# Gated per-token attention across heads, then a normalised gated feed-forward layer

A Trainium2 kernel in raw Bass, and a series of changes to it. Each change is traced through the code, then its result is given.

The kernel handles 2048 tokens in eight chunks of 256, and each engine runs its own program of a prologue, two unrolled steps, a `Fori` loop and unrolled last steps. TensorE computes the K, Q, V, output and feed-forward layers from high and low float32r parts, the head-by-head scores of each token and the attention products. ScalarE evacuates PSUM and takes the exponentials, VectorE does statistics, softmax and residuals, and GpSimd does the powers, low context parts, the output and feed-forward bias adds and 6 of the 16 octets of `spread`. The sync queue moves rows between HBM and SBUF and rearranges `q_t`, `k_t`, V and the attention output. Buffers are single and reused every chunk, and explicit semaphores with counts per chunk order the writes and reads between engines and queues.

## The inputs

The reference program's inputs, by name, type and shape:

~~~text
x: float32 [4, 512, 512]
ctx_2048: float32 [4, 512, 512]
g_xattn: float32 [1]
g_ffn: float32 [1]
L0_xattn_Wq: float32 [512, 512]
L0_xattn_bq: float32 [512]
L0_xattn_Wk: float32 [512, 512]
L0_xattn_bk: float32 [512]
L0_xattn_Wv: float32 [512, 512]
L0_xattn_bv: float32 [512]
L0_xattn_Wo: float32 [512, 512]
L0_xattn_bo: float32 [512]
L0_ffn_weight: float32 [512, 512]
L0_ffn_scale_weight: float32 [512]
L0_ffn_bias: float32 [512]
~~~

## The kernel

This version passes the check below.

~~~python
from contextlib import ExitStack
import concourse.bass as bass
from concourse import mybir
F32 = mybir.dt.float32
F32R = mybir.dt.float32r
ALU = mybir.AluOpType
ACT = mybir.ActivationFunctionType
AXIS_X = mybir.AxisListType.X
P = 128
B, S, D = 4, 512, 512
H, HD = 16, 32
KC = D // P
QH = P // HD
TILES = 2
TOK = TILES * P
CHUNKS = B * S // TOK
PER_B = S // TOK
OCT = 8
OCTS = P // OCT
PAIRS = OCT // 2
HT = H * TILES
BANK = 512
OCTS_A_BANK = BANK // (2 * HT)
POOL_OCTS = 6
EPS = 1e-5
HI, LO = 0, 1
DMA = 16
MOVES = TILES * QH
WARM = (18, 6, 0, 4, 4, 6)
SLOTS = 3
def reached(engine, semaphore, value):
    if not (isinstance(value, int) and value <= 0):
        engine.wait_ge(semaphore, value)
def gated_attention_kernel(nc, x, ctx_t, g_attn, g_ffn, wq_t, bq, wk_t, bk, wv_t, bv, wo_t, bo,
                           wf_t, scale, bf, v_scratch, out):
    stack = ExitStack()
    with stack:
        def sb(name, shape, dt=F32):
            return stack.enter_context(nc.sbuf_tensor(name, shape, dt))
        def psum(name):
            return stack.enter_context(nc.psum_tensor(name, [P, BANK], F32))
        def sem(name):
            return stack.enter_context(nc.semaphore(name))
        weights = {n: sb(f"{n}_parts", [P, 2, KC, D], F32R) for n in ("wv", "wq", "wk", "wo", "wf")}
        ident = sb("ident", [P, P])
        same_token = sb("same_token", [P, OCT])
        bq_col, bk_col = sb("bq_col", [P, KC]), sb("bk_col", [P, KC])
        bv_row, bo_row, bf_row = sb("bv_row", [P, D]), sb("bo_row", [P, D]), sb("bf_row", [P, D])
        gates = sb("gates", [P, 2])
        tanh_g = sb("tanh_g", [P, 2])
        minus_half = sb("minus_half", [P, TILES])
        x_norm = sb("x_norm", [P, TILES, D])
        x_res = sb("x_res", [P, TILES, D])
        stats = [sb(f"stats{i}", [P, TILES, 6]) for i in (1, 2)]
        moments = [sb(f"moments{i}", [P, TILES, 2]) for i in (1, 2)]
        var_eps = [sb(f"var_eps{i}", [P, TILES]) for i in (1, 2)]
        rstd = [sb(f"rstd{i}", [P, TILES]) for i in (1, 2)]
        ctx_raw = sb("ctx_raw", [P, KC, TOK])
        ctx_parts = sb("ctx_parts", [P, 2, KC, TOK], F32R)
        xa_parts = sb("xa_parts", [P, 2, KC, TOK], F32R)
        x2_parts = sb("x2_parts", [P, 2, KC, TOK], F32R)
        q_t, k_t = sb("q_t", [P, KC, TOK]), sb("k_t", [P, KC, TOK])
        v_or_norm = sb("v_or_norm", [P, TILES, D])
        v_rows = x2_norm = v_or_norm
        q_pad = sb("q_pad", [P, H, TILES, P])
        k_keys = sb("k_keys", [P, H, P])
        v_keys = sb("v_keys", [P, TILES * OCTS, HD])
        turned = sb("turned", [P, OCTS, 2, H, 2])
        peak = sb("peak", [P, OCTS, 2])
        probs = sb("probs", [P, OCTS, 2, H])
        total = sb("total", [P, OCTS, 2])
        inv_total = sb("inv_total", [P, OCTS, 2])
        probs_t = sb("probs_t", [P, OCTS, HT])
        spread = sb("spread", [P, OCTS, HT, OCT])
        attn_cols = sb("attn_cols", [P // 2, H, P])
        late = sb("late", [P, 2, TOK * KC])
        attn_t = late[:, 0].rearrange("p (k n) -> p k n", k=KC)
        x2 = late[:, 1].rearrange("p (t n) -> p t n", t=TILES)
        spread_flat = spread[:].rearrange("p o h t -> p (o h t)").rearrange("p (s w) -> p s w", s=2)
        w_raw = [w.rearrange("p (k n) -> p k n", k=KC) for w in (
            spread_flat[:, 0], spread_flat[:, 1], late[:].rearrange("p a n -> p (a n)"))]
        scale_row = x_res[:, 0, :]
        acc = [psum(f"acc{i}") for i in range(2)]
        turn_ps = [psum(f"turn_ps{i}") for i in range(2)]
        score_ps = [psum(f"score_ps{i}") for i in range(2)]
        attn_ps = [psum(f"attn_ps{i}") for i in range(2)]
        biases_in, bv_in, consts_in = sem("biases_in"), sem("bv_in"), sem("consts_in")
        w_in = [[sem(f"w_in{i}_{j}") for j in range(2)] for i in range(SLOTS)]
        x_in, res_in, ctx_in = sem("x_in"), sem("res_in"), sem("ctx_in")
        q_moved, k_moved = sem("q_moved"), sem("k_moved")
        a_moved = [sem(f"a_moved{t}") for t in range(TILES)]
        v_saved, v_in = sem("v_saved"), sem("v_in")
        y_saved = [sem(f"y_saved{t}") for t in range(TILES)]
        sp_passed, dve_passed = sem("sp_passed"), sem("dve_passed")
        zeroed, consts_made, gates_done, rows_scaled = (
            sem("zeroed"), sem("consts_made"), sem("gates_done"), sem("rows_scaled"))
        w_scaled, w_hi, w_lo = sem("w_scaled"), sem("w_hi"), sem("w_lo")
        v_mm, q_mm, k_mm, o_mm, f_mm = (sem(n) for n in ("v_mm", "q_mm", "k_mm", "o_mm", "f_mm"))
        score_mm, attn_mm, x1_turned, x2_turned = (
            sem(n) for n in ("score_mm", "attn_mm", "x1_turned", "x2_turned"))
        v_out, q_out, k_out, o_out, f_out, a_out = (
            sem(n) for n in ("v_out", "q_out", "k_out", "o_out", "f_out", "a_out"))
        x1_hi, x1_lo, x2_hi, x2_lo, ctx_hi, ctx_lo, at_hi, at_lo = (
            sem(n) for n in ("x1_hi", "x1_lo", "x2_hi", "x2_lo", "ctx_hi", "ctx_lo", "at_hi", "at_lo"))
        s_turned, s_peak, s_sub, s_exp, s_total, s_inv, s_probs, s_back = (
            sem(n) for n in ("s_turned", "s_peak", "s_sub", "s_exp", "s_total", "s_inv", "s_probs", "s_back"))
        spread_dve, spread_pool = sem("spread_dve"), sem("spread_pool")
        n_stats = [sem(f"n{i}_stats") for i in (1, 2)]
        n_aggr = [sem(f"n{i}_aggr") for i in (1, 2)]
        n_eps = [sem(f"n{i}_eps") for i in (1, 2)]
        n_rstd = [sem(f"n{i}_rstd") for i in (1, 2)]
        n_done = [sem(f"n{i}_done") for i in (1, 2)]
        res_biased, x2_biased = sem("res_biased"), sem("x2_biased")
        x_rows = x.rearrange("b s d -> (b s) d")
        out_rows = out.rearrange("b s d -> (b s) d")
        def tiles_of(rows, c):
            return rows[bass.ds(c * TOK, TOK), :].rearrange("(t p) n -> p t n", p=P)
        def pieces(w):
            return w.rearrange("(k p) n -> p k n", p=P)
        W_ORDER = [("wk", wk_t, 0, 1), ("wq", wq_t, 1, 1), ("wv", wv_t, 2, 1), ("wo", wo_t, 0, 2), ("wf", wf_t, 2, 2)]
        def half(w, j):
            return w[:, :, D // 2 * j:D // 2 * (j + 1)]
        block = stack.enter_context(nc.Block())
        def steps(engine, step, ahead=2):
            step(0)
            step(1)
            with engine.Fori(2, CHUNKS - ahead) as i:
                step(i)
            for i in range(CHUNKS - ahead, CHUNKS + 1):
                step(i)
        def exists(c):
            return not isinstance(c, int) or 0 <= c < CHUNKS
        def first(c):
            return isinstance(c, int) and c == 0
        def final(c):
            return isinstance(c, int) and c == CHUNKS - 1
        def late_f(c):
            return isinstance(c, int) and c == CHUNKS - 3
        @block.sync
        def _(sp):
            def load_x(c):
                reached(sp, x1_turned, TILES * c)
                sp.sem_inc(sp_passed, 1)
                sp.dma_start(x_norm[:], tiles_of(x_rows, c)).then_inc(x_in, DMA)
            def load_res(c):
                reached(sp, o_out, TILES * c)
                sp.sem_inc(sp_passed, 1)
                sp.dma_start(x_res[:], tiles_of(x_rows, c)).then_inc(res_in, DMA)
            def load_ctx(c):
                reached(sp, ctx_lo, c)
                sp.sem_inc(sp_passed, 1)
                sp.dma_start(ctx_raw[:], ctx_t[:, bass.ds(c * TOK, TOK)].rearrange(
                    "(k p) n -> p k n", p=P)).then_inc(ctx_in, DMA)
            def move_q(c):
                sp.wait_ge(q_out, KC * (c + 1))
                sp.sem_inc(sp_passed, 1)
                reached(sp, score_mm, 2 * c)
                for t in range(TILES):
                    for q in range(QH):
                        sp.dma_start(
                            q_pad[HD * t:HD * (t + 1), q::QH, t, :],
                            q_t[HD * q:HD * (q + 1), :, P * t:P * (t + 1)]).then_inc(q_moved, DMA)
            def move_k(c):
                sp.wait_ge(k_out, KC * (c + 1))
                sp.sem_inc(sp_passed, 1)
                reached(sp, score_mm, 2 * c)
                for t in range(TILES):
                    for q in range(QH):
                        sp.dma_start(
                            k_keys[HD * t:HD * (t + 1), q::QH, :],
                            k_t[HD * q:HD * (q + 1), :, P * t:P * (t + 1)]).then_inc(k_moved, DMA)
            def save_v(c):
                sp.wait_ge(v_out, TILES * (c + 1))
                sp.sem_inc(sp_passed, 1)
                for t in range(TILES):
                    sp.dma_start(v_scratch[bass.ds(c * TOK + P * t, P), :].rearrange("(n s) e -> s n e", s=2),
                                 v_rows[:, t, :]).then_inc(v_saved, DMA)
            def load_v(c):
                sp.wait_ge(v_saved, TILES * DMA * (c + 1))
                reached(sp, attn_mm, 2 * c)
                sp.sem_inc(sp_passed, 1)
                sp.dma_start(v_keys[:], v_scratch[bass.ds(c * TOK, TOK), :].rearrange(
                    "(o t) (g d) -> (t g) o d", t=OCT, d=HD)).then_inc(v_in, DMA)
            def move_attn(c):
                sp.wait_ge(a_out, 4 * (c + 1))
                sp.sem_inc(sp_passed, 1)
                reached(sp, at_lo, TILES * c)
                for t in range(TILES):
                    for q in range(QH):
                        sp.dma_start(
                            attn_t[HD * q:HD * (q + 1), :, P * t:P * (t + 1)],
                            attn_cols[HD * t:HD * (t + 1), q::QH, :]).then_inc(a_moved[t], DMA)
            def save_y(c):
                for t in range(TILES):
                    sp.wait_ge(f_out, TILES * c + t + 1)
                    sp.sem_inc(sp_passed, 1)
                    sp.dma_start(out_rows[bass.ds(c * TOK + P * t, P), :], x2[:, t, :]).then_inc(y_saved[t], DMA)
            def load_w(n, j):
                _, w, slot, count = W_ORDER[n]
                if count > 1:
                    sp.wait_ge(w_lo, 2 * (slot + 1))
                sp.dma_start(half(w_raw[slot], j), half(pieces(w), j)).then_inc(w_in[slot][j], DMA)
            load_ctx(0)
            load_w(0, 0)
            load_x(0)
            load_w(0, 1)
            for col, dram in ((bk_col, bk), (bq_col, bq)):
                sp.dma_start(col[:], dram).then_inc(biases_in, DMA)
            for n in (1, 2):
                for j in range(2):
                    load_w(n, j)
            sp.dma_start(bv_row[:], bv.partition_broadcast(P)).then_inc(bv_in, DMA)
            load_x(1)
            load_ctx(1)
            load_w(3, 0)
            load_w(3, 1)
            sp.wait_ge(zeroed, 2)
            move_k(0)
            move_q(0)
            save_v(0)
            load_w(4, 0)
            load_w(4, 1)
            sp.dma_start(scale_row, scale.partition_broadcast(P)).then_inc(consts_in, DMA)
            for n_gate, dram in enumerate((g_attn, g_ffn)):
                sp.dma_start(gates[:, n_gate:n_gate + 1], dram.partition_broadcast(P)).then_inc(consts_in, DMA)
            for row, dram in ((bo_row, bo), (bf_row, bf)):
                sp.dma_start(row[:], dram.partition_broadcast(P)).then_inc(consts_in, DMA)
            load_v(0)
            load_x(2)
            def sync_step(i):
                if late_f(i - 2):
                    save_y(i - 2)
                if exists(i) and not first(i) and not final(i):
                    load_res(i)
                if exists(i + 2):
                    load_ctx(i + 2)
                if exists(i + 1):
                    move_k(i + 1)
                    if first(i):
                        sp.wait_ge(w_scaled, 2)
                        load_res(i)
                    move_q(i + 1)
                if first(i):
                    sp.wait_ge(w_lo, 2 * len(W_ORDER))
                if exists(i):
                    move_attn(i)
                if final(i):
                    load_res(i)
                if exists(i + 1):
                    save_v(i + 1)
                if exists(i - 1) and not late_f(i - 1):
                    save_y(i - 1)
                if exists(i + 1):
                    load_v(i + 1)
                if exists(i + 3):
                    load_x(i + 3)
            steps(sp, sync_step, ahead=3)
            sp.wait_ge(v_saved, TILES * DMA * CHUNKS)
            for t in range(TILES):
                sp.wait_ge(y_saved[t], DMA * CHUNKS)
        @block.tensor
        def _(pe):
            def bank_free(user, c, b):
                if user in ("v", "o", "f"):
                    pe.wait_ge({"v": v_out, "o": o_out, "f": f_out}[user], TILES * c + b + 1)
                elif user:
                    pe.wait_ge({"q": q_out, "k": k_out}[user], KC * c + 2 * (b + 1))
            def product(dst, left, right, halfway=None):
                terms = [(k, a, b) for k in range(KC) for a, b in ((HI, HI), (HI, LO), (LO, HI))]
                for n, (k, a, b) in enumerate(terms):
                    if halfway and n == len(terms) // 2:
                        halfway()
                    last = pe.matmul(dst, left(a, k), right(b, k), start=(n == 0), stop=(n == len(terms) - 1))
                return last
            def rows_layer(parts, w, done, ready, halfway=None):
                for t in range(TILES):
                    ready(t)
                    product(acc[t][:], lambda a, k: parts[:, a, k, P * t:P * (t + 1)],
                            lambda b, k: weights[w][:, b, k, :],
                            halfway if t == 0 else None).then_inc(done, 1)
            def cols_layer(w, parts, done, prev, prev_c, w_ready=None, between=None):
                for b in range(2):
                    if w_ready:
                        pe.wait_ge(w_lo, w_ready + b)
                    bank_free(prev, prev_c, b)
                    for m in (2 * b, 2 * b + 1):
                        if between and m == KC - 1:
                            between()
                        last = product(acc[b][:, TOK * (m % 2):TOK * (m % 2 + 1)],
                                       lambda a, k: weights[w][:, a, k, P * m:P * (m + 1)],
                                       lambda c, k: parts[:, c, k, :])
                    last.then_inc(done, 1)
            def turn(src, done, t):
                for k in range(KC):
                    last = pe.transpose(turn_ps[t][:, P * k:P * (k + 1)], src[:, t, P * k:P * (k + 1)], ident[:])
                last.then_inc(done, 1)
            def turn_x1(c, prev):
                for t in range(TILES):
                    pe.wait_ge(n_done[0], TILES * c + t + 1)
                    prev(t)
                    turn(x_norm, x1_turned, t)
            def turn_x2(c, prev, tiles=range(TILES)):
                for t in tiles:
                    pe.wait_ge(n_done[1], TILES * c + t + 1)
                    prev(t)
                    turn(x2_norm, x2_turned, t)
            def x1_read(c):
                return lambda t: pe.wait_ge(x1_lo, TILES * c + t + 1)
            def x2_read(c):
                return lambda t: pe.wait_ge(x2_lo, TILES * c + t + 1)
            def v_layer(c):
                rows_layer(ctx_parts, "wv", v_mm, lambda t: bank_free("q", c, t))
            def q_layer(c, w_ready=None):
                pe.wait_ge(x1_lo, TILES * (c + 1))
                cols_layer("wq", xa_parts, q_mm, "k", c, w_ready)
            def k_layer(c, prev, prev_c, w_ready=None, between=None):
                pe.wait_ge(ctx_lo, c + 1)
                cols_layer("wk", ctx_parts, k_mm, prev, prev_c, w_ready, between)
            def o_layer(c, prev, prev_c):
                def ready(t):
                    pe.wait_ge(at_lo, TILES * c + t + 1)
                    bank_free(prev, prev_c, t)
                rows_layer(xa_parts, "wo", o_mm, ready)
            def f_layer(c, prev, prev_c, halfway=None):
                def ready(t):
                    pe.wait_ge(x2_lo, TILES * c + t + 1)
                    bank_free(prev, prev_c, t)
                rows_layer(x2_parts, "wf", f_mm, ready, halfway)
            def score(c):
                pe.wait_ge(q_moved, DMA * MOVES * (c + 1))
                pe.wait_ge(k_moved, DMA * MOVES * (c + 1))
                for b in range(2):
                    reached(pe, s_turned, 2 * c if isinstance(c, int) and c == 0 else 2 * c - 1 + b)
                    for o in range(OCTS_A_BANK):
                        for pair in range(PAIRS):
                            n = PAIRS * (OCTS_A_BANK * b + o) + pair
                            last = pe.matmul(
                                score_ps[b][HD * pair:HD * (pair + 1), 2 * HT * o:2 * HT * (o + 1)],
                                k_keys[:].rearrange("p g (s n) -> p (g s) n", s=2)[:, :, n],
                                q_pad[:].rearrange("p h t (s n) -> p s (h t) n", s=2)[:, :, :, n],
                                start=True, stop=True)
                    last.then_inc(score_mm, 1)
            def attend(c):
                pe.wait_ge(v_in, DMA * (c + 1))
                pe.wait_ge(spread_dve, c + 1)
                pe.wait_ge(spread_pool, c + 1)
                half = OCTS // 2
                for b in range(2):
                    reached(pe, a_out, 4 * c)
                    for o in range(half // 2):
                        for hf in range(2):
                            for t in range(TILES):
                                octet = half * hf + half // 2 * b + o
                                tile = TILES * hf + t
                                last = pe.matmul(
                                    attn_ps[b][HD * tile:HD * (tile + 1), P * o:P * (o + 1)],
                                    v_keys[:, OCTS * t + octet, :],
                                    spread[:, octet, t::TILES, :], start=True, stop=True)
                    last.then_inc(attn_mm, 1)
            def keep_clock(count):
                for _ in range(count):
                    pe.matmul(score_ps[0][:, :P], ident[:], ident[:], start=True, stop=True)
            pe.wait_ge(consts_made, 1)
            keep_clock(WARM[0])
            k_layer(0, None, 0, w_ready=1, between=lambda: turn_x1(0, lambda t: None))
            q_layer(0, w_ready=3)
            pe.wait_ge(w_lo, 6)
            v_layer(0)
            turn_x1(1, x1_read(0))
            keep_clock(WARM[1])
            def tensor_step(i):
                if exists(i):
                    score(i)
                if late_f(i - 2):
                    f_layer(i - 2, "v", i)
                if exists(i - 1):
                    if not exists(i - 2):
                        pe.wait_ge(w_lo, 8)
                    o_layer(i - 1, *(("f", i - 2) if exists(i - 2) else ("v", i)))
                if exists(i + 1):
                    k_layer(i + 1, *(("o", i - 1) if exists(i - 1) else ("v", i)))
                    q_layer(i + 1)
                if exists(i):
                    attend(i)
                if exists(i + 1):
                    if exists(i - 1):
                        turn_x2(i - 1, x1_read(i + 1))
                    v_layer(i + 1)
                    if exists(i - 1) and not late_f(i - 1):
                        if not exists(i - 2):
                            pe.wait_ge(w_lo, 10)
                        f_layer(i - 1, "v", i + 1)
                else:
                    keep_clock(WARM[2 * (i - CHUNKS) + 4])
                    turn_x2(i - 1, x2_read(i - 2), (0,))
                    keep_clock(WARM[2 * (i - CHUNKS) + 5])
                    f_layer(i - 1, "o", i - 1, lambda: turn_x2(i - 1, x2_read(i - 2), (1,)))
                if exists(i + 2):
                    turn_x1(i + 2, x2_read(i - 1) if exists(i - 1) else x1_read(i + 1))
            steps(pe, tensor_step)
        @block.scalar
        def _(act):
            def high(dst, src):
                return nc.scalar.activation(dst, src, ACT.Identity)
            def turned_hi(parts, ready, done, c, free):
                for t in range(TILES):
                    act.wait_ge(ready, TILES * c + t + 1)
                    free()
                    high(parts[:, HI, :, P * t:P * (t + 1)],
                         turn_ps[t][:].rearrange("p (k n) -> p k n", k=KC)).then_inc(done, 1)
            def x1_high(c):
                def free():
                    if exists(c - 2):
                        act.wait_ge(o_mm, TILES * (c - 1))
                    else:
                        reached(act, q_mm, 2 * c)
                turned_hi(xa_parts, x1_turned, x1_hi, c, free)
            def x2_high(c):
                turned_hi(x2_parts, x2_turned, x2_hi, c, lambda: reached(act, f_mm, TILES * c))
            def ctx_high(c):
                act.wait_ge(ctx_in, DMA * (c + 1))
                reached(act, v_mm, 2 * c)
                high(ctx_parts[:, HI], ctx_raw[:]).then_inc(ctx_hi, 1)
            def exp(c):
                act.wait_ge(s_sub, c + 1)
                nc.scalar.activation(probs[:], probs[:], ACT.Exp).then_inc(s_exp, 1)
            def cols_bias(c, dst, bias, ready, moved, done):
                reached(act, moved, DMA * MOVES * c)
                for m in range(KC):
                    if m % 2 == 0:
                        act.wait_ge(ready, 2 * c + m // 2 + 1)
                    nc.scalar.activation(dst[:, m, :], acc[m // 2][:, TOK * (m % 2):TOK * (m % 2 + 1)],
                                         ACT.Identity, bias=bias[:, m:m + 1]).then_inc(done, 1)
            def q_bias(c):
                cols_bias(c, q_t, bq_col, q_mm, q_moved, q_out)
            def k_bias(c):
                cols_bias(c, k_t, bk_col, k_mm, k_moved, k_out)
            def attn_copy(c):
                for t in range(TILES):
                    reached(act, a_moved[t], DMA * QH * c)
                for b in range(2):
                    act.wait_ge(attn_mm, 2 * c + b + 1)
                    for hf in range(2):
                        n = P // 4 * hf + P // 8 * b
                        nc.scalar.activation(
                            attn_cols[:].rearrange("p h (s n) -> p (h s) n", s=2)[:, :, n:n + P // 8]
                            .rearrange("p e (o n) -> p o e n", n=PAIRS),
                            attn_ps[b][P // 2 * hf:P // 2 * (hf + 1), :].rearrange(
                                "p (o e n) -> p o e n", e=2 * H, n=PAIRS), ACT.Identity).then_inc(a_out, 1)
            def attn_high(c):
                act.wait_ge(q_mm, 2 * (c + 2) if exists(c + 1) else 2 * CHUNKS)
                for t in range(TILES):
                    act.wait_ge(a_moved[t], DMA * QH * (c + 1))
                    high(xa_parts[:, HI, :, P * t:P * (t + 1)],
                         attn_t[:, :, P * t:P * (t + 1)]).then_inc(at_hi, 1)
            def w_high(n, j):
                name, _, slot, count = W_ORDER[n]
                if name == "wf":
                    act.wait_ge(w_scaled, j + 1)
                else:
                    act.wait_ge(w_in[slot][j], DMA * count)
                high(half(weights[name][:, HI], j), half(w_raw[slot], j)).then_inc(w_hi, 1)
            ctx_high(0)
            for n, j in ((0, 0), (0, 1), (1, 0), (1, 1)):
                w_high(n, j)
            x1_high(0)
            act.wait_ge(biases_in, 2 * DMA)
            k_bias(0)
            w_high(2, 0)
            w_high(2, 1)
            q_bias(0)
            w_high(3, 0)
            w_high(3, 1)
            ctx_high(1)
            x1_high(1)
            def scalar_step(i):
                if exists(i):
                    exp(i)
                if exists(i + 1):
                    if not first(i):
                        x1_high(i + 1)
                    k_bias(i + 1)
                if first(i):
                    act.wait_ge(consts_in, 5 * DMA)
                    nc.scalar.activation(tanh_g[:], gates[:], ACT.Tanh).then_inc(gates_done, 1)
                if exists(i + 1):
                    q_bias(i + 1)
                if first(i):
                    w_high(4, 0)
                    w_high(4, 1)
                if exists(i):
                    attn_copy(i)
                if exists(i - 1):
                    x2_high(i - 1)
                if exists(i):
                    attn_high(i)
                if exists(i + 2):
                    ctx_high(i + 2)
            steps(act, scalar_step)
        @block.vector
        def _(dve):
            def low(dst, src, hi):
                return nc.vector.tensor_tensor(dst, src, hi.bitcast(F32), ALU.subtract)
            def turned_lo(parts, hi_done, done, c, tiles=range(TILES)):
                for t in tiles:
                    dve.wait_ge(hi_done, TILES * c + t + 1)
                    n = slice(P * t, P * (t + 1))
                    low(parts[:, LO, :, n], turn_ps[t][:].rearrange("p (k n) -> p k n", k=KC),
                        parts[:, HI, :, n]).then_inc(done, 1)
            def row_stats(which, src, c, t):
                if which == 0 and t == 0:
                    dve.wait_ge(x_in, DMA * (c + 1))
                if which == 1:
                    dve.wait_ge(o_out, TILES * c + t + 1)
                nc.vector.bn_stats(stats[which][:, t, :], src[:, t, :]).then_inc(n_stats[which], 1)
            def variance(which, c, tiles):
                done = TILES * c + tiles[-1] + 1
                dve.wait_ge(n_stats[which], done)
                dve.sem_inc(dve_passed, 1)
                for t in tiles:
                    nc.vector.bn_aggr(moments[which][:, t, :], stats[which][:, t, :]).then_inc(n_aggr[which], 1)
                dve.wait_ge(n_aggr[which], done)
                t = slice(tiles[0], tiles[-1] + 1)
                nc.vector.tensor_scalar(var_eps[which][:, t], moments[which][:, t, 1], EPS, None,
                                        ALU.add).then_inc(n_eps[which], len(tiles))
            def norm_stats(which, src, c, tiles=(0, 1)):
                for t in tiles:
                    row_stats(which, src, c, t)
                variance(which, c, tiles)
            def norm_apply(which, src, dst, c, tiles=(0, 1)):
                dve.wait_ge(n_rstd[which], TILES * c + tiles[-1] + 1)
                for t in tiles:
                    nc.vector.tensor_scalar(dst[:, t, :], src[:, t, :], moments[which][:, t, 0:1],
                                            rstd[which][:, t:t + 1], ALU.subtract, ALU.mult
                                            ).then_inc(n_done[which], 1)
            def second_stats(c, t):
                norm_stats(1, x2, c, (t,))
            def second_apply(c, t):
                if t == 0:
                    dve.wait_ge(v_saved, TILES * DMA * (c + 2 if exists(c + 1) else CHUNKS))
                norm_apply(1, x2, x2_norm, c, (t,))
            def scale_w(j):
                _, _, slot, count = W_ORDER[4]
                dve.wait_ge(w_in[slot][j], DMA * count)
                raw = half(w_raw[slot], j)
                nc.vector.tensor_tensor(raw, raw, scale_row[:, D // 2 * j:D // 2 * (j + 1)].unsqueeze(1)
                                        .broadcast_to([P, KC, D // 2]), ALU.mult).then_inc(w_scaled, 1)
            def w_low(n, j):
                name, _, slot, _ = W_ORDER[n]
                dve.wait_ge(w_hi, 2 * n + j + 1)
                low(half(weights[name][:, LO], j), half(w_raw[slot], j),
                    half(weights[name][:, HI], j)).then_inc(w_lo, 1)
            def v_bias(c, t):
                dve.wait_ge(v_mm, TILES * c + t + 1)
                if exists(c - 2):
                    dve.wait_ge(x2_turned, TILES * (c - 1))
                else:
                    reached(dve, v_saved, TILES * DMA * c)
                nc.vector.tensor_tensor(v_rows[:, t, :], acc[t][:], bv_row[:], ALU.add).then_inc(v_out, 1)
            def scores_turn(c):
                flat = turned[:].rearrange("p o a g b -> p (o a g b)")
                for b in range(2):
                    dve.wait_ge(score_mm, 2 * c + b + 1)
                    nc.vector.transpose(flat[:, BANK * b:BANK * (b + 1)], score_ps[b][:]).then_inc(s_turned, 1)
            def own(token):
                return turned[:, :, token, :, token]
            def softmax_a(c):
                dve.wait_ge(s_turned, 2 * (c + 1))
                for s in range(2):
                    nc.vector.tensor_reduce(peak[:, :, s], own(s), AXIS_X, ALU.max).then_inc(s_peak, 1)
                for s in range(2):
                    dve.wait_ge(s_peak, 2 * c + s + 1)
                    last = nc.vector.tensor_tensor(probs[:, :, s, :], own(s),
                                                   peak[:, :, s].unsqueeze(2).broadcast_to([P, OCTS, H]),
                                                   ALU.subtract)
                last.then_inc(s_sub, 1)
            def softmax_b(c):
                dve.wait_ge(s_exp, c + 1)
                nc.vector.tensor_reduce(total[:], probs[:], AXIS_X, ALU.add).then_inc(s_total, 1)
                dve.wait_ge(s_total, c + 1)
                nc.vector.reciprocal(inv_total[:], total[:]).then_inc(s_inv, 1)
                dve.wait_ge(s_inv, c + 1)
                nc.vector.tensor_tensor(probs[:], probs[:], inv_total[:].unsqueeze(3).broadcast_to([P, OCTS, 2, H]),
                                        ALU.mult).then_inc(s_probs, 1)
                dve.wait_ge(s_probs, c + 1)
                nc.vector.transpose(probs_t[:].rearrange("p o c -> p (o c)"),
                                    probs[:].rearrange("p o s g -> p (o s g)")).then_inc(s_back, 1)
            def spread_first(c):
                dve.wait_ge(s_back, c + 1)
                reached(dve, attn_mm, 2 * c)
                n = OCTS - POOL_OCTS
                nc.vector.tensor_tensor(
                    spread[:, :n].rearrange("p o h t -> p (o h) t"),
                    probs_t[:, :n].rearrange("p o h -> p (o h)").unsqueeze(2).broadcast_to([P, n * HT, OCT]),
                    same_token[:].unsqueeze(1).broadcast_to([P, n * HT, OCT]), ALU.mult).then_inc(spread_dve, 1)
            def attn_low(c, t):
                dve.wait_ge(at_hi, TILES * c + t + 1)
                n = slice(P * t, P * (t + 1))
                low(xa_parts[:, LO, :, n], attn_t[:, :, n], xa_parts[:, HI, :, n]).then_inc(at_lo, 1)
            def f_residual(c, t):
                dve.wait_ge(f_mm, TILES * c + t + 1)
                dve.wait_ge(x2_biased, TILES * c + t + 1)
                nc.vector.scalar_tensor_tensor(x2[:, t, :], acc[t][:], tanh_g[:, 1:2], x2[:, t, :],
                                               ALU.mult, ALU.add).then_inc(f_out, 1)
            def o_residual(c, t):
                reached(dve, y_saved[t], DMA * c)
                dve.wait_ge(o_mm, TILES * c + t + 1)
                dve.wait_ge(res_biased, TILES * c + t + 1)
                nc.vector.scalar_tensor_tensor(x2[:, t, :], acc[t][:], tanh_g[:, 0:1], x_res[:, t, :],
                                               ALU.mult, ALU.add).then_inc(o_out, 1)
            nc.vector.memset(k_keys[:], 0.0).then_inc(zeroed, 1)
            w_low(0, 0)
            norm_stats(0, x_norm, 0)
            w_low(0, 1)
            norm_apply(0, x_norm, x_norm, 0)
            w_low(1, 0)
            turned_lo(xa_parts, x1_hi, x1_lo, 0)
            w_low(1, 1)
            w_low(2, 0)
            w_low(2, 1)
            norm_stats(0, x_norm, 1)
            norm_apply(0, x_norm, x_norm, 1)
            dve.wait_ge(bv_in, DMA)
            v_bias(0, 0)
            w_low(3, 0)
            w_low(3, 1)
            v_bias(0, 1)
            turned_lo(xa_parts, x1_hi, x1_lo, 1)
            def vector_step(i):
                if final(i - 1):
                    return last_step(i)
                if exists(i):
                    scores_turn(i)
                    softmax_a(i)
                if final(i):
                    return last_softmax_step(i)
                if exists(i - 1):
                    o_residual(i - 1, 0)
                softmax_b(i)
                if exists(i - 1):
                    o_residual(i - 1, 1)
                if exists(i + 1) and not first(i):
                    turned_lo(xa_parts, x1_hi, x1_lo, i + 1)
                spread_first(i)
                if first(i):
                    dve.wait_ge(consts_in, 5 * DMA)
                    scale_w(0)
                    scale_w(1)
                    dve.wait_ge(gates_done, 1)
                    for row, n in ((bo_row, 0), (bf_row, 1)):
                        nc.vector.tensor_scalar(row[:], row[:], tanh_g[:, n:n + 1], None,
                                                ALU.mult).then_inc(rows_scaled, 1)
                if exists(i - 1):
                    for t in range(TILES):
                        second_stats(i - 1, t)
                        second_apply(i - 1, t)
                if exists(i + 2):
                    norm_stats(0, x_norm, i + 2)
                    if first(i):
                        w_low(4, 0)
                        w_low(4, 1)
                    norm_apply(0, x_norm, x_norm, i + 2)
                if exists(i - 1):
                    turned_lo(x2_parts, x2_hi, x2_lo, i - 1)
                v_bias(i + 1, 0)
                v_bias(i + 1, 1)
                if not late_f(i - 1):
                    attn_low(i, 0)
                    attn_low(i, 1)
                    if exists(i - 1):
                        f_residual(i - 1, 0)
                        f_residual(i - 1, 1)
            def last_softmax_step(i):
                attn_low(i - 1, 0)
                attn_low(i - 1, 1)
                f_residual(i - 2, 0)
                softmax_b(i)
                f_residual(i - 2, 1)
                spread_first(i)
                o_residual(i - 1, 0)
                second_stats(i - 1, 0)
                o_residual(i - 1, 1)
                second_apply(i - 1, 0)
                second_stats(i - 1, 1)
                turned_lo(x2_parts, x2_hi, x2_lo, i - 1, (0,))
                second_apply(i - 1, 1)
                turned_lo(x2_parts, x2_hi, x2_lo, i - 1, (1,))
                for t in range(TILES):
                    attn_low(i, t)
                    f_residual(i - 1, t)
            def last_step(i):
                o_residual(i - 1, 0)
                second_stats(i - 1, 0)
                second_apply(i - 1, 0)
                o_residual(i - 1, 1)
                row_stats(1, x2, i - 1, 1)
                turned_lo(x2_parts, x2_hi, x2_lo, i - 1, (0,))
                variance(1, i - 1, (1,))
                second_apply(i - 1, 1)
                turned_lo(x2_parts, x2_hi, x2_lo, i - 1, (1,))
                f_residual(i - 1, 0)
                f_residual(i - 1, 1)
            steps(dve, vector_step)
        @block.gpsimd
        def _(pool):
            def root(which, c, first=0, count=TILES):
                t = slice(first, first + count)
                pool.wait_ge(n_eps[which], TILES * c + first + count)
                nc.gpsimd.tensor_tensor(rstd[which][:, t], var_eps[which][:, t], minus_half[:, t],
                                        ALU.pow).then_inc(n_rstd[which], count)
            def ctx_low(c):
                pool.wait_ge(ctx_hi, c + 1)
                nc.gpsimd.tensor_tensor(ctx_parts[:, LO], ctx_raw[:], ctx_parts[:, HI].bitcast(F32),
                                        ALU.subtract).then_inc(ctx_lo, 1)
            def res_bias(c):
                pool.wait_ge(res_in, DMA * (c + 1))
                for t in range(TILES):
                    nc.gpsimd.tensor_tensor(x_res[:, t, :], x_res[:, t, :], bo_row[:], ALU.add
                                            ).then_inc(res_biased, 1)
            def x2_bias(c):
                for t in range(TILES):
                    pool.wait_ge(n_done[1], TILES * c + t + 1)
                    nc.gpsimd.tensor_tensor(x2[:, t, :], x2[:, t, :], bf_row[:], ALU.add
                                            ).then_inc(x2_biased, 1)
            def spread_last(c):
                pool.wait_ge(s_back, c + 1)
                reached(pool, attn_mm, 2 * c)
                first = OCTS - POOL_OCTS
                nc.gpsimd.tensor_tensor(
                    spread[:, first:].rearrange("p o h t -> p (o h) t"),
                    probs_t[:, first:].rearrange("p o h -> p (o h)").unsqueeze(2).broadcast_to(
                        [P, POOL_OCTS * HT, OCT]),
                    same_token[:].unsqueeze(1).broadcast_to([P, POOL_OCTS * HT, OCT]),
                    ALU.mult).then_inc(spread_pool, 1)
            made = sem("made")
            nc.gpsimd.memset(ident[:], 0.0).then_inc(made, 1)
            nc.gpsimd.memset(same_token[:], 1.0).then_inc(made, 1)
            nc.gpsimd.memset(minus_half[:], -0.5).then_inc(made, 1)
            pool.wait_ge(made, 3)
            nc.gpsimd.affine_select(out=ident[:], in_=ident[:], compare_op=ALU.not_equal, fill=1.0, base=0,
                                    pattern=[[-1, P]], channel_multiplier=1).then_inc(consts_made, 1)
            nc.gpsimd.affine_select(out=same_token[:], in_=same_token[:], compare_op=ALU.is_ge, fill=0.0, base=0,
                                    pattern=[[-H, 2], [-2 * H, PAIRS]], channel_multiplier=1).then_inc(made, 1)
            pool.wait_ge(made, 4)
            nc.gpsimd.affine_select(out=same_token[:], in_=same_token[:], compare_op=ALU.is_ge, fill=0.0,
                                    base=H - 1, pattern=[[H, 2], [2 * H, PAIRS]], channel_multiplier=-1).then_inc(consts_made, 1)
            ctx_low(0)
            root(0, 0)
            nc.gpsimd.memset(q_pad[:], 0.0).then_inc(zeroed, 1)
            root(0, 1)
            ctx_low(1)
            pool.wait_ge(w_lo, 8)
            pool.wait_ge(consts_made, 2)
            def pool_step(i):
                if exists(i):
                    spread_last(i)
                if exists(i - 1):
                    root(1, i - 1, 0, 1)
                    root(1, i - 1, 1, 1)
                if exists(i + 2):
                    root(0, i + 2)
                if exists(i - 1):
                    x2_bias(i - 1)
                if exists(i):
                    if first(i):
                        pool.wait_ge(rows_scaled, 2)
                    res_bias(i)
                if exists(i + 2):
                    ctx_low(i + 2)
            steps(pool, pool_step)
def kernel(**inputs):
    import numpy as _np
    import concourse.bacc as _bacc
    from concourse import mybir as _mybir
    from concourse.bass_utils import run_bass_kernel_spmd as _run
    a = {k: _np.asarray(v) for k, v in inputs.items()}
    def cols(v):
        return v.reshape(KC, P).T
    arrays = {
        "x": a["x"],
        "ctx_t": a["ctx_2048"].reshape(B * S, D).T,
        "g_attn": a["g_xattn"],
        "g_ffn": a["g_ffn"],
        "wq_t": a["L0_xattn_Wq"].T, "bq": cols(a["L0_xattn_bq"]),
        "wk_t": a["L0_xattn_Wk"].T, "bk": cols(a["L0_xattn_bk"]),
        "wv_t": a["L0_xattn_Wv"].T, "bv": a["L0_xattn_bv"],
        "wo_t": a["L0_xattn_Wo"].T, "bo": a["L0_xattn_bo"],
        "wf_t": a["L0_ffn_weight"].T, "scale": a["L0_ffn_scale_weight"], "bf": a["L0_ffn_bias"],
    }
    arrays = {k: _np.ascontiguousarray(v) for k, v in arrays.items()}
    nc = _bacc.Bacc("TRN2", target_bir_lowering=False, num_devices=1)
    args = [nc.dram_tensor(k, v.shape, _mybir.dt.from_np(v.dtype), kind="ExternalInput").ap()
            for k, v in arrays.items()]
    args.append(nc.dram_tensor("v_scratch", (B * S, D), _mybir.dt.float32, kind="Internal").ap())
    args.append(nc.dram_tensor("out", (B, S, D), _mybir.dt.float32, kind="ExternalOutput").ap())
    gated_attention_kernel(nc, *args)
    r = _run(nc, [arrays], core_ids=[0])
    return r.results[0]["out"]
~~~

## The check

Each version is built for the chip and then run in the instruction-level simulator with its race detector on. The run must end, and the outputs must be finite and agree with the reference within bounds. A version can fail by a data race (a PSUM bank conflict among them), a semaphore race, a deadlock, NaN or inf, wrong values, a read of memory that it has not written, or a refusal by the build. The simulator fills memory that was never written with NaN and refuses most reads of bytes that still belong to an earlier tile.

## Change 1, to the kernel above

~~~diff
--- before.py
+++ after.py
@@ -46,6 +46,7 @@
         same_token = sb("same_token", [P, OCT])
         bq_col, bk_col = sb("bq_col", [P, KC]), sb("bk_col", [P, KC])
         bv_row, bo_row, bf_row = sb("bv_row", [P, D]), sb("bo_row", [P, D]), sb("bf_row", [P, D])
+        scale_row = sb("scale_row", [P, D])
         gates = sb("gates", [P, 2])
         tanh_g = sb("tanh_g", [P, 2])
         minus_half = sb("minus_half", [P, TILES])
@@ -79,7 +80,6 @@
         spread_flat = spread[:].rearrange("p o h t -> p (o h t)").rearrange("p (s w) -> p s w", s=2)
         w_raw = [w.rearrange("p (k n) -> p k n", k=KC) for w in (
             spread_flat[:, 0], spread_flat[:, 1], late[:].rearrange("p a n -> p (a n)"))]
-        scale_row = x_res[:, 0, :]
         acc = [psum(f"acc{i}") for i in range(2)]
         turn_ps = [psum(f"turn_ps{i}") for i in range(2)]
         score_ps = [psum(f"score_ps{i}") for i in range(2)]
@@ -220,7 +220,7 @@
             save_v(0)
             load_w(4, 0)
             load_w(4, 1)
-            sp.dma_start(scale_row, scale.partition_broadcast(P)).then_inc(consts_in, DMA)
+            sp.dma_start(scale_row[:], scale.partition_broadcast(P)).then_inc(consts_in, DMA)
             for n_gate, dram in enumerate((g_attn, g_ffn)):
                 sp.dma_start(gates[:, n_gate:n_gate + 1], dram.partition_broadcast(P)).then_inc(consts_in, DMA)
             for row, dram in ((bo_row, bo), (bf_row, bf)):
@@ -230,15 +230,12 @@
             def sync_step(i):
                 if late_f(i - 2):
                     save_y(i - 2)
-                if exists(i) and not first(i) and not final(i):
+                if exists(i) and not final(i):
                     load_res(i)
                 if exists(i + 2):
                     load_ctx(i + 2)
                 if exists(i + 1):
                     move_k(i + 1)
-                    if first(i):
-                        sp.wait_ge(w_scaled, 2)
-                        load_res(i)
                     move_q(i + 1)
                 if first(i):
                     sp.wait_ge(w_lo, 2 * len(W_ORDER))
~~~

The change gives `scale_row` its own SBUF tensor instead of a view of `x_res`, and issues `load_res(0)` at the start of the first `sync_step` without the wait on `w_scaled`. Two things are to be checked: whether nothing else still uses `x_res` when `load_res(0)` writes it, and whether every later transfer on the sync queue is ordered by its own waits without `w_scaled`.

With `scale_row` a tensor of its own, `x_res` is touched by `load_res`, `res_bias` and `o_residual` alone. `res_bias(0)` waits for `res_in` at 16, `o_residual(0, t)` for `res_biased` at t + 1, and `load_res(1)` for `o_out` at 2. One load is issued per chunk, at the head of steps 0 to 6 and late in step 7, and each waits until the previous chunk's rows have been read. `load_res(0)` is the first write of the buffer and has no earlier user to wait for.

`move_q(1)` waits for `q_out` at 8 and `score_mm` at 2. `move_attn(0)` writes `late`, where `wf` was staged. The kept wait for `w_lo` at 10 covers that, because `w_low(4, j)` follows `w_high(4, j)`, which waits on `w_scaled`. `save_v(1)` waits on `v_out`, `load_v(1)` on `v_saved` and `attn_mm`, and `load_x(3)` on `x1_turned`. `scale_w` still waits for `consts_in` at 80, so all five constant loads have landed before it reads. Every transfer keeps an order of its own.

Verdict: it passes the check.

Result: the version passed the check.

## Change 2, on top of change 1

This one passes the check and is taken as given; a later change starts from it.

~~~diff
--- before.py
+++ after.py
@@ -626,15 +626,18 @@
             def vector_step(i):
                 if final(i - 1):
                     return last_step(i)
-                if exists(i):
-                    scores_turn(i)
-                    softmax_a(i)
+                scores_turn(i)
+                if first(i - 1):
+                    o_residual(i - 1, 0)
+                softmax_a(i)
                 if final(i):
                     return last_softmax_step(i)
-                if exists(i - 1):
+                if first(i - 1):
+                    o_residual(i - 1, 1)
+                elif exists(i - 1):
                     o_residual(i - 1, 0)
                 softmax_b(i)
-                if exists(i - 1):
+                if exists(i - 1) and not first(i - 1):
                     o_residual(i - 1, 1)
                 if exists(i + 1) and not first(i):
                     turned_lo(xa_parts, x1_hi, x1_lo, i + 1)
~~~

## Change 3, on top of change 2

~~~diff
--- before.py
+++ after.py
@@ -46,7 +46,6 @@
         same_token = sb("same_token", [P, OCT])
         bq_col, bk_col = sb("bq_col", [P, KC]), sb("bk_col", [P, KC])
         bv_row, bo_row, bf_row = sb("bv_row", [P, D]), sb("bo_row", [P, D]), sb("bf_row", [P, D])
-        scale_row = sb("scale_row", [P, D])
         gates = sb("gates", [P, 2])
         tanh_g = sb("tanh_g", [P, 2])
         minus_half = sb("minus_half", [P, TILES])
@@ -80,6 +79,7 @@
         spread_flat = spread[:].rearrange("p o h t -> p (o h t)").rearrange("p (s w) -> p s w", s=2)
         w_raw = [w.rearrange("p (k n) -> p k n", k=KC) for w in (
             spread_flat[:, 0], spread_flat[:, 1], late[:].rearrange("p a n -> p (a n)"))]
+        scale_row = x_res[:, 0, :]
         acc = [psum(f"acc{i}") for i in range(2)]
         turn_ps = [psum(f"turn_ps{i}") for i in range(2)]
         score_ps = [psum(f"score_ps{i}") for i in range(2)]
@@ -220,7 +220,7 @@
             save_v(0)
             load_w(4, 0)
             load_w(4, 1)
-            sp.dma_start(scale_row[:], scale.partition_broadcast(P)).then_inc(consts_in, DMA)
+            sp.dma_start(scale_row, scale.partition_broadcast(P)).then_inc(consts_in, DMA)
             for n_gate, dram in enumerate((g_attn, g_ffn)):
                 sp.dma_start(gates[:, n_gate:n_gate + 1], dram.partition_broadcast(P)).then_inc(consts_in, DMA)
             for row, dram in ((bo_row, bo), (bf_row, bf)):
@@ -230,12 +230,15 @@
             def sync_step(i):
                 if late_f(i - 2):
                     save_y(i - 2)
-                if exists(i) and not final(i):
+                if exists(i) and not first(i) and not final(i):
                     load_res(i)
                 if exists(i + 2):
                     load_ctx(i + 2)
                 if exists(i + 1):
                     move_k(i + 1)
+                    if first(i):
+                        sp.wait_ge(w_scaled, 2)
+                        load_res(i)
                     move_q(i + 1)
                 if first(i):
                     sp.wait_ge(w_lo, 2 * len(W_ORDER))
~~~

The change makes `scale_row` a view of `x_res[:, 0, :]` again and issues `load_res(0)` only after a wait on `w_scaled`, keeping the earlier `o_residual` calls in vector step 1. Two things are to be checked: whether `load_res(0)` writes `x_res` only after `scale_w` has read `scale_row`, and whether `res_biased` can reach chunk 0's counts while the vector queue waits in `o_residual` before `softmax_a(1)`.

`scale_w` runs after `dve.wait_ge(consts_in, 5 * DMA)`, which all five constant loads must complete, the one into `scale_row` included. Each of the two `scale_w` calls adds 1 to `w_scaled` when it completes. The sync queue waits for `w_scaled` at 2 and only then issues `load_res(0)`; the head of the step excludes `first(i)`, so there is one load. The scale's landing, both reads and the overwriting of `x_res` stand in a chain.

`o_residual(0, 0)` waits for `res_biased` at 1. `res_bias(0)` needs `rows_scaled` at 2, set in vector step 0, and `res_in` at 16. `load_res(0)` stands behind `load_ctx(2)`, `move_k(1)` and `w_scaled`. These need `ctx_lo` at 2 from the GpSimd prologue, `k_out` at 8 from `k_bias(1)` in ScalarE's step 0, and `scale_w` in vector step 0. `o_mm` needs `score(1)`, whose `move_q(1)` follows the load, and `at_lo` and `v_out` from vector step 0. `softmax_a(1)` releases only `exp(1)` in ScalarE's step 1, which none of these needs. The vector queue's wait is satisfied.

Verdict: it passes the check.

Result: the version passed the check.

## Change 4, to the kernel above

~~~diff
--- before.py
+++ after.py
@@ -748,6 +748,10 @@
             root(0, 0)
             nc.gpsimd.memset(q_pad[:], 0.0).then_inc(zeroed, 1)
             root(0, 1)
+            pool.wait_ge(q_out, KC)
+            for q in range(QH):
+                nc.gpsimd.dma_start(q_pad[HD:2 * HD, q::QH, 1, :],
+                                    q_t[HD * q:HD * (q + 1), :, P:]).then_inc(q_moved, DMA)
             ctx_low(1)
             pool.wait_ge(w_lo, 8)
             pool.wait_ge(consts_made, 2)
~~~

Before `ctx_low(1)`, the GpSimd queue now waits for `q_out` and issues four DMAs from the second tile of `q_t` into `q_pad`, each incrementing `q_moved`. Two things are to be checked: whether these writes are ordered against the memset of `q_pad`, `move_q(0)` and the reads in `score`, and whether the `q_moved` thresholds in `score` and `cols_bias` still stand for every move they cover.

The copies write `q_pad[HD:2 * HD, q::QH, 1, :]`, partitions 32 to 63, which `nc.gpsimd.memset(q_pad[:], 0.0)` zeroes shortly before. The memset's completion shows in `zeroed`. Before the copies the GpSimd queue waits on `n_eps[0]` in `root(0, 1)` and on `q_out`, set by `q_bias(0)` from `q_mm`; neither follows from `zeroed`, which the sync queue alone awaits. The Trainium skill's page "GPSIMD Engine Reference" gives each Q7 core 16 partitions, has a pair of cores generate a DMA's descriptors, and states that consecutive Pool instructions are no barrier between cores. Nothing orders the copies behind the memset, so the copies race with the memset. `move_q(0)` waits for `zeroed` and so follows the memset, yet its second tile overlaps the copies without an order.

Chunk 0 now makes 12 moves, 192 increments, against the 128 that `score(0)` and chunk 1's `cols_bias` wait for. Any sufficient part of them passes, so `q_pad` can be read and `q_t` rewritten early. Those waits act only once moves have landed, while the first copy already clashes with the memset.

Verdict: it fails with a data race.

Result: the version failed with a data race.

~~~text
RaceCondition: Single-core race (core 0)
WRITE(q_pad) without proper synchronization with prior op WRITE(q_pad) which is Pool instruction #14, but this WRITE is only synchronized with Pool instructions through #13. The current op is SDMA packets on SWDGE queue 0 (qPoolDynamic) engines 0,1,2,3,4,5,6,7,8,9,10,11,12,13,14,15 (#0 on engine 0).
Prior Instruction I-2934 :  PL Memset out=[dt.float32@q_pad_set:[[4096, 128], [1, 4096]]] mode=Const constant=0  update:S[zeroed]++1
Current Instruction I-2938 :  PL DMACopy wait:S[q_out]>=4 out=[dt.float32@q_pad_set+131200:[[4096, 32], [1024, 4], [1, 128]]] in=[dt.float32@q_t_set+128:[[1024, 32], [256, 4], [1, 128]]] queue=qPoolDynamic mode=Copy oob_is_err=True cce_op=AluOpType.bypass single_packet=False ant_dge_precooked=False  update:S[q_moved]+=16
~~~
